# A change to a kernel

A Trainium2 kernel in raw Bass. Each change is traced through the code before it is run; then its result is given, and at the end why.

## The inputs

From the reference program:

~~~python
kernel_name = 'mk_gps_d2_gnn_r16_dc8b11'
~~~

The reference program's inputs, by name, type and shape:

~~~text
x: float32 [6250, 256]
src: int32 [106250]
dst: int32 [106250]
edge_attr_4: float32 [106250, 4]
edge_attr_8: float32 [106250, 8]
node_vec1: float32 [6250, 1]
L0_gnn_W: float32 [256, 256]
L0_gnn_att_src: float32 [4, 64]
L0_gnn_att_dst: float32 [4, 64]
L0_gnn_bias: float32 [256]
L0_mix_w_qkv: float32 [256, 768]
L0_mix_b_qkv: float32 [768]
L0_mix_kln_g: float32 [32]
L0_mix_kln_b: float32 [32]
L0_mix_vln_g: float32 [32]
L0_mix_vln_b: float32 [32]
L0_mix_w1: float32 [256, 256]
L0_mix_b1: float32 [256]
L0_mix_w2: float32 [256, 256]
L0_mix_b2: float32 [256]
L0_ffn_Wr: float32 [256, 8]
L0_ffn_br: float32 [8]
L0_ffn_W1: float32 [8, 256, 512]
L0_ffn_b1: float32 [8, 512]
L0_ffn_W2: float32 [8, 512, 256]
L0_ffn_b2: float32 [8, 256]
L0_ffn_gamma: float32 [256]
L0_ffn_beta: float32 [256]
L1_gnn_sc_w0: float32 [64, 64]
L1_gnn_sc_w1: float32 [64, 64]
L1_gnn_lin1_w0: float32 [64, 64]
L1_gnn_lin1_w1: float32 [64, 64]
L1_gnn_fc_w1: float32 [8, 64]
L1_gnn_fc_w2: float32 [64, 256]
L1_gnn_lin2_w00: float32 [64, 64]
L1_gnn_lin2_w01: float32 [64, 64]
L1_gnn_lin2_w10: float32 [64, 64]
L1_gnn_lin2_w11: float32 [64, 64]
L1_mix_Wqkv: float32 [1536, 256]
L1_mix_Wout: float32 [256, 512]
L1_mix_bout: float32 [256]
L1_ffn_attention_mask: float32 [8, 1, 1, 256]
L1_ffn_wr: float32 [256, 1]
L1_ffn_br: float32 [1]
L1_ffn_w1: float32 [256, 1024]
L1_ffn_b1: float32 [1024]
L1_ffn_w2: float32 [1024, 256]
L1_ffn_b2: float32 [256]
~~~

## The kernel

This version passes the check below. Parts that the changes do not touch are left out, as marked.

~~~python
from contextlib import ExitStack, contextmanager
import concourse.bass as bass
from concourse import mybir
F32 = mybir.dt.float32
I32 = mybir.dt.int32
BF16 = mybir.dt.bfloat16
U32 = mybir.dt.uint32
U16 = mybir.dt.uint16
ALU = mybir.AluOpType
ACT = mybir.ActivationFunctionType
AX = mybir.AxisListType
N = 6250
C = 256
R = 125
TILES = N // R
CH = 2 * R
CHUNKS = N // CH
E = 106250
P = 128
# ... lines 20 to 29 left out
NB = 2
QB = FULL // NB
H0, D0 = 4, 64
# ... lines 33 to 42 left out
TAB0 = C + H0
# ... lines 44 to 52 left out
def sweep(eng, n, body, m=2, ahead=1):
    for u in range(m):
        body(u, u % m, u, u)
    blocks = (n - ahead - m) // m
    with eng.Fori(1, blocks + 1) as k:
        for r in range(m):
            body(k * m + r, r, m, m * blocks + m - 1)
    for u in range(m + m * blocks, n):
        body(u, u % m, u, u)
# ... lines 62 to 88 left out
def hold(eng, sem, value):
    eng.wait_ge(sem, value)
    eng.nop(nofuse=True)
# ... lines 92 to 104 left out
        last = nc.vector.tensor_scalar(xn[:, t, :], x[:, t, :], rn[:, t, 0:1], rn[:, t, 1:2], ALU.mult, ALU.add)
    return last
def front0(env, acc, den, iota, adst_all):
    nc, a, sem, ident, ones, stats = (env[k] for k in ("nc", "a", "sem", "ident", "ones", "stats"))
# ... lines 109 to 111 left out
    with ExitStack() as ctx:
        sb = lambda n, s, d=F32: ctx.enter_context(nc.sbuf_tensor("f0_" + n, s, d))
        pb = lambda n, s: ctx.enter_context(nc.psum_tensor("f0_" + n, s, F32))
# ... lines 115 to 118 left out
        xt = sb("xt", [R, 4, 2, C])
# ... lines 120 to 122 left out
        xnT = sb("xnT", [128, 4, 2, CH])
# ... lines 124 to 132 left out
        pT, pH, pX = pb("pT", [128, 2, 512]), pb("pH", [128, 2, 512]), pb("pX", [P, NB, 512])
# ... lines 134 to 138 left out
        s_var, s_rstd, s_rn, s_xn, s_T, s_xnT, s_h, s_hrow = (
# ... lines 140 to 142 left out
        with nc.Block() as block:
            @block.sync
            def _(sp):
                def load(u, s):
                    rows_dma(sp, xt[:, s, :, :], x_v[u], s_x[s])
# ... lines 148 to 151 left out
                def store(u, s):
                    sp.wait_ge(s_xnT, u + 1)
                    sp.dma_start(env["xnT_d"][0][:, :, bass.ds(u * CH, CH)], xnT[:, s, :, :]).then_inc(s_sx[s], 16)
                    sp.wait_ge(s_hrow, 2 * u + 2)
                    rows_dma(sp, tab_v[u], hrow[:, s, :, 0:TAB0], s_st[s])
                def step(u, s, lo, hi):
                    if lo >= 4:
                        sp.wait_ge(s_xn, u - 3)
                    load(u, s)
                    if lo == 3:
                        edges(0, "dst", s_dst)
                        sp.dma_start(tailM[:, :], a["dst"][FULL * GE:E].rearrange("(o e) -> o e", o=1)).then_inc(s_dst, 16)
                    if lo == 5:
                        edges(1, "src", s_src)
                    if lo >= 5:
                        store(u - 5, (s - 5) % 4)
# ... lines 168 to 183 left out
                def step(u, s, lo, hi):
                    hold(pool, s_var, u + 1)
                    nc.gpsimd.tensor_tensor(out=rn[:, s % 2, :, 0], in0=ve[:, s % 2, :], in1=mhalf[:, :], op=ALU.pow)\
                      .then_inc(s_rstd, 1)
                    if hi < 12 or lo == CHUNKS - 1:
                        n = min(lo, 12)
                        end = NPAD if n == 12 else n * ZC + ZC
                        nc.gpsimd.memset(acc[:, :, n * ZC:end], 0.0)
                        nc.gpsimd.memset(den[:, n * ZC:end], 0.0)
# ... lines 193 to 270 left out
            def _(act):
# ... lines 272 to 285 left out
                def normalize(u, s, lo):
# ... lines 287 to 289 left out
                    for t in range(2):
                        last = nc.scalar.activation(xn[:, s % 2, t, :], xt[:, s, t, :], ACT.Identity,
                                                    bias=rn[:, s % 2, t, 1:2], scale=rn[:, s % 2, t, 0:1])
                    last.then_inc(s_xn, 1)
                def turn(u, s, lo):
                    if lo >= 4:
                        hold(act, s_sx[s], (u // 4) * 16)
                    hold(act, s_T, u + 1)
                    nc.scalar.copy(xnT[:, s, :, :], pT[:, s % 2, 0:2 * CH].rearrange("p (k n) -> p k n", k=2))\
                      .then_inc(s_xnT, 1)
# ... lines 300 to 389 left out
def edges0(env, acc, den, pI, adst_all):
    nc, a, sem, ident, ones = (env[k] for k in ("nc", "a", "sem", "ident", "ones"))
    srcI, baseI, g0, g0b = env["srcI"], env["baseI"], env["g0"], env["g0b"]
# ... lines 393 to 395 left out
    with ExitStack() as ctx:
        sb = lambda n, s, d=F32: ctx.enter_context(nc.sbuf_tensor("e0_" + n, s, d))
        pb = lambda n, s: ctx.enter_context(nc.psum_tensor("e0_" + n, s, F32))
# ... lines 399 to 413 left out
        pT = pb("pT", [128, 1024])
        pE = pb("pE", [P, 512])
        pU = pb("pU", [128, 2, 512])
# ... lines 417 to 421 left out
        s_ix, s_oh, s_T, s_ohT, s_E, s_lg, s_ed, s_p, s_ohp, s_acc, s_add = (
# ... lines 423 to 440 left out
        s_blank, s_zd, s_ew, s_kw, s_wo, s_t1, s_tc1 = (
            sem("ahead_" + n) for n in ("blank", "zeros", "weights", "key_weights", "out_weights", "turned", "copied"))
        s_td1 = [sem(f"ahead_stored{i}") for i in range(2)]
        s_am, s_amT, s_am1, s_amr, s_amrc, s_amb, s_dt, s_zp, s_gb, s_ad = (
            sem("tab_" + n) for n in ("max", "T", "max1", "row", "row_copied", "broadcast", "ready", "pad", "self", "store"))
        def one_pass():
            with nc.Block() as block:
                @block.gpsimd
                def _(pool):
                    def step(g, s, lo, hi, k):
                        hold(pool, s_ix, g + 1)
                        for j in range(GT):
                            nc.gpsimd.indirect_dma_start(
                                out=rows[:, s, j, :], out_offset=None, in_=env["tab0"],
                                in_offset=bass.IndirectOffsetOnAxis(ap=ix[:, s, j:j + 1], axis=0))\
                              .then_inc(s_gat[s], 16)
                    blocks(pool, step)
                @block.sync
                def _(sp):
# ... lines 460 to 478 left out
                    def fold_weights():
                        sp.dma_start(w1[:, :, :], a["L0_mix_w1"].rearrange("(k p) n -> p k n", p=128)).then_inc(s_ew, 16)
                        sp.dma_start(b1c[:, :], a["L0_mix_b1"].rearrange("(k p) -> p k", p=128)).then_inc(s_ew, 16)
                        sp.dma_start(gk[:, 0, :], a["L0_mix_kln_g"].rearrange("(o d) -> o d", o=1).broadcast_to([128, HD]))\
                          .then_inc(s_ew, 16)
                        sp.dma_start(gk[:, 1, :], a["L0_mix_kln_b"].rearrange("(o d) -> o d", o=1).broadcast_to([128, HD]))\
                          .then_inc(s_ew, 16)
                        for h in range(4):
                            for i, n in enumerate(("L0_mix_vln_g", "L0_mix_vln_b")):
                                sp.dma_start(gv[HD * h:HD * (h + 1), i:i + 1], a[n].rearrange("(d o) -> d o", o=1))\
                                  .then_inc(s_ew, 16)
                    def query_biases():
                        bq = a["L0_mix_b_qkv"].rearrange("(h s d o) -> h s d o", s=3, d=HD, o=1)
                        for h in range(8):
                            sp.dma_start(bqc[HD * (h % 4):HD * (h % 4 + 1), h // 4:h // 4 + 1], bq[h, 0]).then_inc(s_ew, 16)
                    def edge_mlp():
                        sp.wait_ge(s_zd, 16)
                        for j in range(T1):
                            sp.dma_start(env["ew1_d"][8 * j:8 * j + 8, j // 2, 64 * (j % 2):64 * (j % 2) + 64],
                                         a["L1_gnn_fc_w1"]).then_inc(s_ew, 16)
                        for r in range(2):
                            for i, b in enumerate((0, 3, 2, 1)):
                                sp.dma_start(env["ew2_d"][64 * r:64 * r + 64, 64 * i:64 * i + 64],
                                             a["L1_gnn_fc_w2"][:, 64 * b:64 * b + 64]).then_inc(s_ew, 16)
# ... lines 503 to 510 stand in the diff
                        sp.dma_start(gam[0:R, 0, :], row_bc(a["L0_ffn_gamma"], R)).then_inc(s_ew, 16)
                        sp.dma_start(gam[0:R, 1, :], row_bc(a["L0_ffn_beta"], R)).then_inc(s_ew, 16)
                    def ahead(lo, hi):
                        if lo == SLOTS - 1:
                            blanks()
                            turned_ahead()
                        if lo == LATE:
# ... lines 518 to 524 left out
                        if lo == GROUPS - 1:
                            for i in range(2):
                                sp.wait_ge(s_td1[i], 48)
                            sp.wait_ge(s_ew, 16 * (12 + 8 + T1 + 8 + 7))
# ... lines 529 to 541 left out
                def _(act):
                    def stage(g, s, lo):
                        if lo >= SLOTS:
                            hold(act, s_acc, g - SLOTS + 1)
                        nc.scalar.copy(ix[:, s, :], srcI[:, bass.ds(g * GT, GT)]).then_inc(s_ix, 1)
                    def turn(g, s, lo):
                        if lo >= 2:
                            hold(act, s_E, g - 1)
                        hold(act, s_T, g + 1)
                        nc.scalar.copy(ohT[:, s % 2, :, :],
                                       pT[0:W, 0:P * GT].rearrange("p (j e) -> p j e", e=P))\
                          .then_inc(s_ohT, 1)
                    def store_turned(n):
                        b, k = n // 2, n % 2
                        to = (env["wkv1_d"][:, k, 512 * b:512 * b + 512] if n < 4 else
                              env["woT1_d"][:, 2 * k:2 * k + 2, :].rearrange("p k c -> p (k c)"))
                        act.wait_ge(s_tc1, n + 1)
                        act.dma_start(to, turned1[:, n % 2, :]).then_inc(s_td1[n % 2], 16)
                        if n == 1:
                            act.dma_start(wk1[:, 0, :].rearrange("p (k f) -> p k f", k=2),
                                          a["L1_mix_Wout"].rearrange("(k p) f -> p k f", p=128)).then_inc(s_wo, 16)
                    def step(g, s, lo, hi, k):
# ... lines 564 to 577 left out
                        nc.scalar.activation(p[:, s % 3, :, 0:H0], ee[:, 2 + s % 2, :, :], ACT.Exp).then_inc(s_p, 1)
# ... lines 579 to 742 left out
                def _(pe):
                    def turn(g, s, lo):
                        if lo >= 1:
                            pe.wait_ge(s_ohT, g)
                        hold(pe, s_oh, g + 1)
                        for j in range(GT):
                            last = nc.tensor.transpose(pT[0:W, P * j:P * (j + 1)], oh[:, s, j, :], ident[:, :])
                        last.then_inc(s_T, 1)
# ... lines 751 to 759 left out
                    def sums(g, s, lo):
# ... lines 761 to 763 left out
                        for j in range(GT):
                            for k in range(2):
                                nc.tensor.matmul(pU[:, s % 2, 2 * W * k:2 * W * (k + 1)], rows[:, s, j, 128 * k:128 * k + 128],
                                                 ohp[:, s % 3, j, 2 * k:2 * k + 2, :], start=j + k == 0, stop=j == GT - 1,
                                                 skip_group_check=True)
# ... lines 769 to 807 left out
                            nc.tensor.matmul(pS[:, 0:260], env["zeros"][0:1, :],
                                             env["zeros"][0:1, 0:65].unsqueeze(1).broadcast_to([1, 4, 65]), start=True,
                                             stop=False, skip_group_check=True).then_inc(s_kv, 1)
                            nc.tensor.matmul(pKV[:, :], env["zeros"][0:1, :],
                                             env["zeros"][0:1, :].unsqueeze(1).broadcast_to([1, 4, 128]), start=True,
                                             stop=True).then_inc(s_kv, 1)
# ... lines 814 to 861 left out
        with nc.Block() as block:
# ... lines 863 to 900 left out
            def _(v):
# ... lines 902 to 908 left out
                for g in range(2):
                    last = nc.vector.tensor_scalar(kdiag[:, g, :], ident[:, :], ksum[:, g:g + 1], None, ALU.mult)
# ... lines 911 to 939 left out
                nc.vector.tensor_copy(m1[:, :, :], pU[:, :, 0:C]).then_inc(s_f["mc"], 1)
                v.wait_ge(s_f["g"], 1)
                nc.vector.tensor_tensor(out=g0[:, :, :], in0=pG[:, :, 0:C], in1=w1[:, :, :], op=ALU.add)
                nc.vector.tensor_tensor(out=g0b[:, :], in0=pQ[:, 0, 0:2], in1=b1c[:, :], op=ALU.add)
                v.drain()
def row_bc(ap, parts):
    return ap.rearrange("(o n) -> o n", o=1).broadcast_to([parts, ap.shape[0]])
def back0(env, acc, den):
    nc, a, sem, ident, ones, stats = (env[k] for k in ("nc", "a", "sem", "ident", "ones", "stats"))
    cv = env["chunk_view"]
    g0, g0b, pself = env["g0"], env["g0b"], env["pself"]
    x_v, tab_v, x1_v = cv(env["x_in"]), cv(env["tab0"]), cv(env["x_d"][0])
    with ExitStack() as ctx:
# ... lines 953 to 964 stand in the diff
        ya = sb("ya", [R, 2, C])
        yb = sb("yb", [R, 2, C])
        xx = sb("xx", [R, 2, 2, C])
        x1 = sb("x1", [R, 2, 2, C])
        xn1 = sb("xn1", [R, 2, 2, C])
# ... lines 970 to 980 stand in the diff
            sem("b0_" + n) for n in ("sums", "U", "H", "gelu", "O", "x1", "var", "rstd", "scales", "xn1", "T", "xT", "den",
                                     "read", "xsum", "xscale", "xx"))
        with nc.Block() as block:
            @block.sync
            def _(sp):
                def load(u, s):
                    rows_dma(sp, xt[:, s, :, :], x_v[u], s_ld[s])
                    rows_dma(sp, ht[:, s, :, :], tab_v[u], s_ld[s])
                    sp.dma_start(xnT[:, s, :, :], env["xnT_d"][0][:, :, bass.ds(u * CH, CH)]).then_inc(s_ld[s], 16)
# ... lines 990 to 1008 stand in the diff
                    sp.wait_ge(s_sx[i], 16 * n)
            @block.scalar
            def _(act):
                def pick(u, s, lo):
                    if lo >= 2:
# ... lines 1014 to 1031 stand in the diff
                                                    bias=rn[:, s, t, 1:2], scale=rn[:, s, t, 0:1])
                    last.then_inc(s_xn1, 1)
# ... lines 1034 to 1063 stand in the diff
                pool.drain()
                def step(u, s, lo, hi):
                    hold(pool, s_var, u + 1)
                    nc.gpsimd.tensor_tensor(out=rn[:, s, :, 0], in0=ve[:, :], in1=mhalf[:, :], op=ALU.pow)\
                      .then_inc(s_rstd, 1)
                sweep(pool, CHUNKS, step)
            @block.vector
            def _(v):
                def scales(u, s, lo):
# ... lines 1073 to 1101 stand in the diff
                    nc.vector.tensor_tensor(out=yb[:, :, :], in0=ya[:, :, :],
                                            in1=pU[:, s, :].rearrange("p (t c) -> p t c", t=2), op=ALU.add)
                    v.drain().then_inc(s_rd, 1)
                    if lo >= 1:
                        finish(u - 1, 1 - s)
                    nc.vector.tensor_tensor(
                        out=ya[:, :, :].rearrange("p t (h c) -> p t h c", h=H0),
                        in0=yb[:, :, :].rearrange("p t (h c) -> p t h c", h=H0),
                        in1=dn[:, :, :].unsqueeze(3).broadcast_to([R, 2, H0, D0]), op=ALU.mult)
                    v.drain()
                    v.wait_ge(s_xx, u + 1)
                    nc.vector.tensor_tensor(out=yb[:, :, :], in0=ya[:, :, :], in1=xx[:, s, :, :], op=ALU.add)
                    v.drain()
                    v.wait_ge(s_O, u + 1)
                    if lo >= 2:
                        v.wait_ge(s_xn1, u - 1)
                        v.wait_ge(s_st[s], (u // 2) * 32)
                    nc.vector.tensor_tensor(out=x1[:, s, :, :], in0=yb[:, :, :],
# ... lines 1120 to 1134 stand in the diff
                    for t in range(2):
# ... lines 1136 to 1154 stand in the diff
                    if lo >= 1:
                        pe.wait_ge(s_xT, u)
                    for k in range(2):
                        for t in range(2):
# ... lines 1159 to 1192 stand in the diff
    x1_v, x2_v = cv(env["x_d"][0]), cv(env["x_d"][1])
    NF = 2 * F0 // 128
    with ExitStack() as ctx:
        sb = lambda n, s, d=F32: ctx.enter_context(nc.sbuf_tensor("m_" + n, s, d))
        pb = lambda n, s: ctx.enter_context(nc.psum_tensor("m_" + n, s, F32))
        w1 = sb("w1", [128, 2, 2, F0])
        w2 = sb("w2", [128, NF, C])
        b1 = sb("b1", [128, NF])
# ... lines 1201 to 1206 left out
        xnT = sb("xnT", [128, 4, 2, CH])
# ... lines 1208 to 1217 left out
        xT = sb("xT", [128, 2, 2, CH])
        pH, pO, pT = pb("pH", [128, NF // 2, 512]), pb("pO", [R, 512]), pb("pT", [128, 512])
# ... lines 1220 to 1229 left out
        lin, trow, bout = env["g0"][:, :, 0:128], sb("trow", [R, 2, 2, C]), sb("bout", [R, C])
# ... lines 1231 to 1245 left out
        s_ld = [sem(f"m_load{i}") for i in range(4)]
        s_st = [sem("m_store0"), sem("m_store1")]
        s_sx = [sem("m_storeT0"), sem("m_storeT1")]
        s_H, s_g, s_O, s_Or, s_x2, s_var, s_rstd, s_xn2, s_T, s_xT = (
            sem("m_" + n) for n in ("H", "gelu", "O", "Oread", "x2", "var", "rstd", "xn2", "T", "xT"))
        with nc.Block() as block:
            @block.sync
            def _(sp):
                def load(u, s):
                    rows_dma(sp, x1[:, s, :, :], x1_v[u], s_ld[s])
                    sp.dma_start(xnT[:, s, :, :], env["xnT_d"][1][:, :, bass.ds(u * CH, CH)]).then_inc(s_ld[s], 16)
# ... lines 1257 to 1300 left out
                def store(u, s):
                    sp.wait_ge(s_x2, u + 1)
                    rows_dma(sp, x2_v[u], xo[:, s, :, :], s_st[s])
                    sp.wait_ge(s_xT, u + 1)
                    sp.dma_start(env["xnT_d"][2][:, :, bass.ds(u * CH, CH)], xT[:, s, :, :]).then_inc(s_sx[s], 16)
# ... lines 1306 to 1336 left out
            def _(act):
# ... lines 1338 to 1348 left out
                def turn(u, s, lo):
                    if lo >= 2:
                        hold(act, s_sx[s], (u // 2) * 16)
                        hold(act, s_Y, u - 1)
                    hold(act, s_T, u + 1)
                    nc.scalar.copy(xT[:, s, :, :], pT[:, 0:2 * CH].rearrange("p (k n) -> p k n", k=2)).then_inc(s_xT, 1)
                def step(u, s, lo, hi):
                    if lo >= 2:
                        hold(act, s_O, u - 1)
                    for f in range(NF):
                        if f % 2 == 0:
                            hold(act, s_H, NF // 2 * u + f // 2 + 1)
                        x = nc.scalar.activation(hT[:, s % 2, f, :], pH[:, f // 2, (f % 2) * CH:(f % 2 + 1) * CH], ACT.Gelu,
                                                 bias=b1[:, f:f + 1])
# ... lines 1363 to 1543 left out
                    last = nc.tensor.matmul(pO[0:1, 0:E8], env["x1sum"][:, k:k + 1], wr[:, k, :], start=k == 0, stop=k == 1)
# ... lines 1545 to 1584 left out
                def turn(u, s, lo):
                    pe.wait_ge(s_xn2, u + 1)
                    if lo >= 1:
                        pe.wait_ge(s_xT, u)
                    for k in range(2):
                        for t in range(2):
                            last = nc.tensor.transpose(pT[:, k * CH + t * R:k * CH + t * R + R],
                                                       xn2[:, s, t, 128 * k:128 * k + 128], ident[0:R, 0:R])
                    last.then_inc(s_T, 1)
# ... lines 1594 to 1624 left out
def edges1(env, z):
    nc, a, sem, ident = (env[k] for k in ("nc", "a", "sem", "ident"))
    srcI, baseI = env["srcI"], env["baseI"]
    PAIRS = T1 // 2
# ... lines 1629 to 1631 left out
        sb = lambda n, s, d=F32: ctx.enter_context(nc.sbuf_tensor("e1_" + n, s, d))
        pb = lambda n, s: ctx.enter_context(nc.psum_tensor("e1_" + n, s, F32))
# ... lines 1634 to 1638 left out
        w1, w2 = env["e1_w1"], env["e1_w2"]
# ... lines 1640 to 1649 left out
        pH = pb("pH", [128, 512])
        pT = pH[0:8 * T1, P * PAIRS:P * (PAIRS + 1)]
        pW, pU, pKV, pS = pb("pW", [P, 4, 512]), pb("pU", [128, 512]), pb("pKV", [128, 512]), pb("pS", [128, 512])
# ... lines 1653 to 1660 left out
        s_ix, s_T, s_esT, s_F, s_h, s_W, s_msg, s_eq, s_oh, s_acc, s_us, s_flip, s_add = (
            sem("e1_" + n) for n in ("ix", "T", "esT", "F", "silu", "W", "msg", "equal", "oh", "acc", "copied", "flip",
                                     "added"))
# ... lines 1664 to 1686 left out
                    def step(g, r, lo, hi, c):
                        hold(pool, s_ix, g + 1)
                        for j in range(T1):
                            nc.gpsimd.indirect_dma_start(
                                out=rows[:, r % PER, j, :], out_offset=None, in_=env["tab1"],
                                in_offset=bass.IndirectOffsetOnAxis(ap=ix[:, r % PER, j:j + 1], axis=0))\
                              .then_inc(s_gat[r % PER], 16)
# ... lines 1694 to 1878 left out
                    def front(g, s, lo, c):
                        if lo >= 1:
                            pe.wait_ge(s_h, g)
                        hold(pe, s_es[s], (c + 1) * 32)
                        nc.tensor.transpose(pT, es[:, s, :, :].rearrange("p j f -> p (j f)"), ident[:, :])\
                          .then_inc(s_T, 1)
# ... lines 1885 to 1965 left out
                            nc.tensor.matmul(pS[:, :], env["zeros"][0:1, :],
                                             env["zeros"][0:1, :].unsqueeze(1).broadcast_to([1, 4, 128]), start=True, stop=False,
                                             skip_group_check=True)
# ... lines 1969 to 2000 left out
    nc, a, sem, ident, stats, attr = (env[k] for k in ("nc", "a", "sem", "ident", "stats", "attr"))
# ... lines 2002 to 2005 left out
        sb = lambda n, s, d=F32: ctx.enter_context(nc.sbuf_tensor("b1_" + n, s, d))
        pb = lambda n, s: ctx.enter_context(nc.psum_tensor("b1_" + n, s, F32))
        sc_w, lin2, wr, br = (env["b1_" + n] for n in ("sc", "lin2", "wr", "br"))
        xt = sb("xt", [R, 3, 2, C])
        xnT = sb("xnT", [128, 3, 2, CH])
# ... lines 2011 to 2020 left out
        s_ld = [sem(f"b1_load{i}") for i in range(3)]
# ... lines 2022 to 2027 left out
                def load(u, s):
                    rows_dma(sp, xt[:, s, :, :], x2_v[u], s_ld[s])
                    sp.dma_start(xnT[:, s, :, :], env["xnT_d"][2][:, :, bass.ds(u * CH, CH)]).then_inc(s_ld[s], 16)
                def store(u, s):
                    sp.wait_ge(s_y, u + 1)
                    rows_dma(sp, out_v[u], yy[:, s, :, :], s_st[s])
                    sp.wait_ge(s_w, u + 1)
                    rows_dma(sp, xn_v[u], xn[:, s, :, :], s_st[s])
                def step(u, r, lo, hi):
                    if lo >= 3:
                        sp.wait_ge(s_x3, u - 2)
                        sp.wait_ge(s_A, u - 2)
                    load(u, r % 3)
                    if lo >= 3:
                        store(u - 3, (r + 1) % 2)
# ... lines 2043 to 2051 left out
                def step(u, s, lo, hi):
                    hold(pool, s_var, u + 1)
                    nc.gpsimd.tensor_tensor(out=rn[:, s, 0, :], in0=ve[:, :], in1=mhalf[:, :], op=ALU.pow)\
                      .then_inc(s_rstd, 1)
# ... lines 2056 to 2058 left out
                def pick(u, s, lo):
                    if lo >= 2:
                        hold(act, s_A, u - 1)
                    nc.scalar.copy(zs[:, s, :, :], z[:, :, bass.ds(u * CH, CH)]).then_inc(s_zs, 1)
# ... lines 2063 to 2086 left out
                def step(u, r, lo, hi):
                    s = r % 2
                    if lo == 0:
                        pick(0, 0, 0)
                    if hi <= CHUNKS - 2:
                        pick(u + 1, 1 - s, lo + 1)
                    gated(u, s, lo)
                    if lo >= 1:
                        normalize(u - 1, 1 - s, lo - 1)
                    if lo == CHUNKS - 1:
                        normalize(u, s, lo)
# ... lines 2098 to 2143 left out
                            nc.tensor.matmul(pB[:, s, t * C:t * C + C], xnT[:, q, k, tt], env["g0"][:, k, :],
                                             start=k == 0, stop=k == 1)
# ... lines 2146 to 2160 left out
                def step(u, r, lo, hi):
                    products(u, r, lo)
                sweep(pe, CHUNKS, step, 6)
def ffn1(env):
    nc, a, sem, ident, ones, wsel = (env[k] for k in ("nc", "a", "sem", "ident", "ones", "wsel"))
    NF = F1 // 128
# ... lines 2167 to 2174 left out
    with ExitStack() as ctx:
        sb = lambda n, s, d=F32: ctx.enter_context(nc.sbuf_tensor("o_" + n, s, d))
        pb = lambda n, s: ctx.enter_context(nc.psum_tensor("o_" + n, s, F32))
        w1 = sb("w1", [128, 2, F1])
        w2 = sb("w2", [128, NF, C])
        b1 = sb("b1", [128, NF])
        b2 = sb("b2", [R, C])
        onesB, before, beforeB = sb("onesB", [R, R], BF16), sb("before", [R, R]), sb("beforeB", [R, R], BF16)
# ... lines 2183 to 2195 left out
        both = sb("both", [R, 2, TILES], BF16)
# ... lines 2197 to 2213 left out
        xnT = sb("xnT", [128, 2, 2, CH])
# ... lines 2215 to 2218 left out
        pH, pO, pS = pb("pH", [128, NF // 2, 512]), pb("pO", [R, 2, 512]), pb("pS", [128, 512])
        pT = pb("pT", [128, 512])
# ... lines 2221 to 2224 left out
        s_T, s_xT, s_H, s_g, s_O, s_y, s_o = (sem("o_" + n) for n in ("T", "xT", "H", "gelu", "O", "y", "out"))
# ... lines 2226 to 2333 left out
        with nc.Block() as block:
# ... lines 2335 to 2395 left out
            def _(act):
# ... lines 2397 to 2404 left out
                def inputs(u):
                    if u >= 2:
                        act.wait_ge(s_H, (u - 1) * (NF // 2))
                    act.wait_ge(s_T, u + 1)
                    n = R * tiles(u)
                    nc.scalar.copy(xnT[:, u % 2, :, 0:n],
                                   pT[:, 0:2 * CH].rearrange("p (k n) -> p k n", k=2)[:, :, 0:n]).then_inc(s_xT, 1)
# ... lines 2412 to 2426 left out
            def _(pe):
# ... lines 2428 to 2437 left out
                nc.tensor.matmul(pS[0:R, 0:2 * TILES], totb[:, :], triB[:, 0:2 * TILES], start=False, stop=True,
                                 skip_group_check=True)
# ... lines 2440 to 2451 left out
                def turn(u):
                    if u >= 1:
                        pe.wait_ge(s_xT, u)
                    pe.wait_ge(s_xg[u % 2], 16 * sum(tiles(i) for i in range(u % 2, u + 1, 2)))
                    for k in range(2):
                        for t in range(tiles(u)):
                            last = nc.tensor.transpose(pT[:, k * CH + t * R:k * CH + t * R + R],
                                                       xg[:, u % 4, t, 128 * k:128 * k + 128], ident[0:R, 0:R])
                    last.then_inc(s_T, 1)
                def hidden(u):
                    pe.wait_ge(s_xT, u + 1)
                    n = R * tiles(u)
                    for f in range(NF):
                        if f % 2 == 0 and u >= 1:
                            pe.wait_ge(s_g, NF // 2 * (u - 1) + f // 2 + 1)
# ... lines 2467 to 2470 left out
                        if f % 2:
                            last.then_inc(s_H, 1)
# ... lines 2473 to 2475 left out
                for u in range(UNITS):
# ... lines 2477 to 2480 left out
                    for t in range(tiles(u)):
                        for f in range(NF):
                            if t == 0 and f % 2 == 0:
                                pe.wait_ge(s_g, NF // 2 * u + f // 2 + 1)
# ... lines 2485 to 2488 left out
                    last.then_inc(s_O, 1)
            @block.vector
            def _(v):
                select(v)
                v.wait_ge(s_w, 64)
                for u in range(UNITS):
# ... lines 2495 to 2498 left out
                    v.wait_ge(s_O, u + 1)
# ... lines 2500 to 2515 left out
def phase(env):
    nc, used = env["nc"], []
    with ExitStack() as ctx:
        def sem(name):
            used.append(ctx.enter_context(nc.semaphore(name)))
            return used[-1]
        env["sem"] = sem
# ... lines 2523 to 2528 left out
def gps_kernel(nc, a, out):
# ... lines 2530 to 2533 left out
    with nc.allow_non_contiguous_dma(reason="bias columns and rows of a strided weight"), ExitStack() as ctx:
        sb = lambda n, s, d=F32: ctx.enter_context(nc.sbuf_tensor(n, s, d))
        env = dict(
            nc=nc, a=a, chunk_view=chunk_view, x_in=a["x"], out=out,
            tab0=dram("tab0", (N, TAB0)),
            dst_tab=dram("dst_tab", (NPAD, 24), BF16),
            tab1=dram("tab1", (N, C)),
            xnT_d=[dram(f"xnT{i}", (128, 2, N)) for i in range(3)],
# ... lines 2542 to 2546 left out
            ident=sb("ident", [128, 128]), ones=sb("ones", [128, 128]), zeros=sb("zeros", [1, 128]),
# ... lines 2548 to 2550 left out
            g0=sb("mix0_g", [128, 2, C]), g0b=sb("mix0_b", [128, 2]),
            pself=sb("pself", [R, TILES, H0]),
            x1sum=sb("x1sum", [128, 2]), wsel=sb("wsel", [R, TILES]),
# ... lines 2554 to 2557 left out
        env["s_rows"] = [ctx.enter_context(nc.semaphore(f"edge_rows{i}")) for i in range(SLOTS)]
        ident, ones, zeros = env["ident"], env["ones"], env["zeros"]
        with phase(env):
            s_zero = env["sem"]("const_zeroed")
            with nc.Block() as block:
                @block.gpsimd
                def _(pool):
                    nc.gpsimd.memset(ident[:, :], 0.0).then_inc(s_zero, 1)
                    nc.gpsimd.memset(ones[:, :], 1.0)
                    nc.gpsimd.memset(zeros[:, :], 0.0)
                    pool.wait_ge(s_zero, 1)
                    nc.gpsimd.affine_select(out=ident[:, :], in_=ident[:, :], compare_op=ALU.not_equal, fill=1.0,
                                            base=0, pattern=[[-1, 128]], channel_multiplier=1)
                    pool.drain()
        with ExitStack() as first:
# ... lines 2573 to 2579 stand in the diff
                edges0(env, acc, den, pI, adst_all)
            with phase(env):
                back0(env, acc, den)
        with ExitStack() as second:
            z = second.enter_context(nc.sbuf_tensor("sum1", [128, 4, NPAD], F32))
            for name, shape in (("b1_sc", [128, 2, 128]), ("b1_lin2", [128, 2, 64]), ("b1_br", [R, 1]),
                                ("e1_w1", [8 * T1, T1 // 2, 128]), ("e1_w2", [128, C])):
                env[name] = second.enter_context(nc.sbuf_tensor(name, shape, F32))
# ... lines 2588 to 2597 left out
def kernel(**inputs):
# ... lines 2599 to 2603 left out
    for name, value in inputs.items():
# ... lines 2605 to 2613 left out
~~~

## The check

Each version is built for the chip and then run in the instruction-level simulator with its race detector on. The run must end, and the outputs must be finite and agree with the reference within bounds. A version can fail by a data race, a semaphore race, a deadlock, NaN or inf, wrong values, a read of memory that it has not written, or a refusal by the build. The simulator fills memory that was never written with NaN and refuses most reads of bytes that still belong to an earlier tile.

## Change 1, to the kernel above

~~~diff
--- before.py
+++ after.py
@@ -503,8 +503,8 @@
                     def next_stages():
                         w2, crow = env["b0_w2"], env["b0_crow"]
                         sp.dma_start(w2[:, :, :], a["L0_mix_w2"].rearrange("(k p) n -> p k n", p=128)).then_inc(s_ew, 16)
-                        sp.dma_start(crow[:, 2, :], row_bc(a["L0_gnn_bias"], 1)).then_inc(s_ew, 16)
-                        sp.dma_start(crow[:, 3, :], row_bc(a["L0_mix_b2"], 1)).then_inc(s_ew, 16)
+                        sp.dma_start(crow[:, 2, :], row_bc(a["L0_gnn_bias"], 3)).then_inc(s_ew, 16)
+                        sp.dma_start(crow[:, 3, :], row_bc(a["L0_mix_b2"], 3)).then_inc(s_ew, 16)
                         wr, br, gam = env["m_wr"], env["m_br"], env["m_gam"]
                         sp.dma_start(wr[:, :, :], a["L0_ffn_Wr"].rearrange("(k p) n -> p k n", p=128)).then_inc(s_ew, 16)
                         sp.dma_start(br[:, :], row_bc(a["L0_ffn_br"], 1)).then_inc(s_ew, 16)
@@ -953,12 +953,12 @@
         sb = lambda n, s, d=F32: ctx.enter_context(nc.sbuf_tensor("b0_" + n, s, d))
         pb = lambda n, s: ctx.enter_context(nc.psum_tensor("b0_" + n, s, F32))
         w2, crow = env["b0_w2"], env["b0_crow"]
-        xt = sb("xt", [R, 2, 2, C])
-        ht = sb("ht", [R, 2, 2, TAB0])
-        xnT = sb("xnT", [128, 2, 2, CH])
+        xt = sb("xt", [R, 4, 2, C])
+        ht = sb("ht", [R, 4, 2, TAB0])
+        xnT = sb("xnT", [128, 4, 2, CH])
         us = sb("us", [128, 2, 2, CH])
         ds_ = sb("ds", [H0, 2, CH])
-        gT = sb("gT", [128, 2, CH])
+        gT = sb("gT", [128, 2, 2, CH])
         dn = sb("dn", [R, 2, H0])
         sc_all = sb("sc_all", [R, TILES, 2])
         sc = sb("sc", [R, 2, 2, 2])
@@ -970,11 +970,11 @@
         bn, mv, ve, rn, mhalf = (sb("bn", [R, 2, 6]), sb("mv", [R, 2, 2, 2]), sb("ve", [R, 2]), sb("rn", [R, 2, 2, 2]),
                                  sb("mhalf", [R, 2]))
         xT = sb("xT", [128, 2, 2, CH])
-        pU, pN, pH, pO, pT = (pb("pU", [R, 2, 512]), pb("pN", [R, 512]), pb("pH", [128, 512]), pb("pO", [R, 2, 512]),
-                              pb("pT", [128, 512]))
-        pSum = pb("pSum", [128, 512])
+        pU, pH, pO, pT = (pb("pU", [R, 2, 512]), pb("pH", [128, 2, 512]), pb("pO", [R, 2, 512]), pb("pT", [128, 512]))
+        cpart, crow3, ones3 = sb("cpart", [3, 3, C], BF16), sb("crow3", [3, 2, C], BF16), sb("ones3", [3, R], BF16)
+        xsum = sb("xsum", [128, 2, 2])
         s_z = sem("b0_consts")
-        s_ld = [sem("b0_load0"), sem("b0_load1")]
+        s_ld = [sem(f"b0_load{i}") for i in range(4)]
         s_st = [sem("b0_store0"), sem("b0_store1")]
         s_sx = [sem("b0_storeT0"), sem("b0_storeT1")]
         s_us, s_U, s_H, s_g, s_O, s_x1, s_var, s_rstd, s_rn, s_xn1, s_T, s_xT, s_dn, s_rd, s_sum, s_sc, s_xx = (
@@ -990,19 +990,22 @@
                 def store(u, s):
                     sp.wait_ge(s_x1, u + 1)
                     rows_dma(sp, x1_v[u], x1[:, s, :, :], s_st[s])
+                def store_turned(u, s):
                     sp.wait_ge(s_xT, u + 1)
                     sp.dma_start(env["xnT_d"][1][:, :, bass.ds(u * CH, CH)], xT[:, s, :, :]).then_inc(s_sx[s], 16)
                 def step(u, s, lo, hi):
-                    if lo >= 2:
-                        sp.wait_ge(s_xx, u - 1)
-                        sp.wait_ge(s_rd, u - 1)
-                        sp.wait_ge(s_H, u - 1)
-                    load(u, s % 2)
-                    if lo >= 3:
-                        store(u - 3, (s + 1) % 2)
+                    if lo >= 4:
+                        sp.wait_ge(s_xx, u - 3)
+                        sp.wait_ge(s_rd, u - 3)
+                        sp.wait_ge(s_H, u - 3)
+                    load(u, s)
+                    if lo >= 4:
+                        store(u - 4, s % 2)
+                        store_turned(u - 4, s % 2)
                 sweep(sp, CHUNKS, step, 4)
-                for u in range(CHUNKS - 3, CHUNKS):
+                for u in range(CHUNKS - 4, CHUNKS):
                     store(u, u % 2)
+                    store_turned(u, u % 2)
                 for i in range(2):
                     n = (CHUNKS + 1 - i) // 2
                     sp.wait_ge(s_st[i], 32 * n)
@@ -1014,18 +1017,26 @@
                         hold(act, s_U, u - 1)
                     nc.scalar.copy(us[:, s, :, :], acc[:, :, bass.ds(u * CH, CH)])
                     nc.scalar.copy(ds_[:, s, :], den[:, bass.ds(u * CH, CH)]).then_inc(s_us, 1)
-                def inputs(u, s, lo):
-                    hold(act, s_ld[s], (u // 2 + 1) * 80)
+                def gelu(u, s, lo):
+                    if lo >= 2:
+                        hold(act, s_O, u - 1)
+                    hold(act, s_H, u + 1)
+                    for f in range(2):
+                        last = nc.scalar.activation(gT[:, s, f, :], pH[:, s, f * CH:(f + 1) * CH], ACT.Gelu,
+                                                    bias=g0b[:, f:f + 1])
+                    last.then_inc(s_g, 1)
+                def inputs(u, q, s, lo):
+                    hold(act, s_ld[q], (u // 4 + 1) * 80)
                     if lo >= 2:
                         hold(act, s_x1, u - 1)
                     hold(act, s_sc, u + 1)
                     for t in range(2):
-                        last = nc.scalar.activation(xx[:, s, t, :], xt[:, s, t, :], ACT.Identity,
+                        last = nc.scalar.activation(xx[:, s, t, :], xt[:, q, t, :], ACT.Identity,
                                                     bias=sc[:, s, t, 1:2], scale=sc[:, s, t, 0:1])
                     last.then_inc(s_xx, 1)
                 def normalize(u, s, lo):
                     if lo >= 2:
-                        hold(act, s_sum, u - 1)
+                        hold(act, s_T, u - 1)
                     hold(act, s_rn, u + 1)
                     for t in range(2):
                         last = nc.scalar.activation(xn1[:, s, t, :], x1[:, s, t, :], ACT.Identity,
@@ -1034,30 +1045,33 @@
                 def turn(u, s, lo):
                     if lo >= 2:
                         hold(act, s_sx[s], (u // 2) * 16)
+                        hold(act, s_sum, u - 1)
                     hold(act, s_T, u + 1)
-                    nc.scalar.copy(xT[:, s, :, :], pT[:, 0:2 * CH].rearrange("p (k n) -> p k n", k=2)).then_inc(s_xT, 1)
-                def step(u, s, lo, hi):
+                    for k in range(2):
+                        last = nc.scalar.activation(xT[:, s, k, :], pT[:, k * CH:k * CH + CH], ACT.Copy,
+                                                    accum_out=xsum[:, s, k:k + 1])
+                    last.then_inc(s_xT, 1)
+                def step(u, r, lo, hi):
+                    s, n = r % 2, (r + 1) % 4
                     if lo == 0:
-                        pick(0, 0, 0)
-                        inputs(0, 0, 0)
+                        for i in range(2):
+                            pick(i, i, i)
+                        gelu(0, 0, 0)
+                        inputs(0, 0, 0, 0)
+                    if lo >= 2:
+                        turn(u - 2, s, lo - 2)
+                    if hi <= CHUNKS - 3:
+                        pick(u + 2, s, lo + 2)
                     if hi <= CHUNKS - 2:
-                        pick(u + 1, 1 - s, lo + 1)
-                    if lo >= 1:
-                        hold(act, s_O, u)
-                    hold(act, s_H, u + 1)
-                    for f in range(2):
-                        last = nc.scalar.activation(gT[:, f, :], pH[:, f * CH:(f + 1) * CH], ACT.Gelu, bias=g0b[:, f:f + 1])
-                    last.then_inc(s_g, 1)
+                        gelu(u + 1, 1 - s, lo + 1)
+                        inputs(u + 1, n, 1 - s, lo + 1)
                     if lo >= 1:
                         normalize(u - 1, 1 - s, lo - 1)
-                    if hi <= CHUNKS - 2:
-                        inputs(u + 1, 1 - s, lo + 1)
-                    if lo >= 1:
-                        turn(u - 1, 1 - s, lo - 1)
                     if lo == CHUNKS - 1:
+                        turn(u - 1, 1 - s, lo)
                         normalize(u, s, lo)
                         turn(u, s, lo)
-                sweep(act, CHUNKS, step)
+                sweep(act, CHUNKS, step, 4, 2)
             @block.gpsimd
             def _(pool):
                 nc.gpsimd.memset(mhalf[:, :], -0.5)
@@ -1073,29 +1087,53 @@
                     if lo >= 2:
                         v.wait_ge(s_xx, u - 1)
                     nc.vector.tensor_copy(sc[:, s, :, :], sc_all[:, bass.ds(u * 2, 2), :]).then_inc(s_sc, 1)
+                def summed(u, s):
+                    v.wait_ge(s_xT, u + 1)
+                    nc.vector.tensor_tensor(out=env["x1sum"][:, :], in0=env["x1sum"][:, :], in1=xsum[:, s, :], op=ALU.add)\
+                      .then_inc(s_sum, 1)
                 def finish(u, s):
                     v.wait_ge(s_rstd, u + 1)
                     nc.vector.scalar_tensor_tensor(out=rn[:, s, :, 1], in0=mv[:, s, :, 0], scalar=-1.0,
                                                    in1=rn[:, s, :, 0], op0=ALU.mult, op1=ALU.mult).then_inc(s_rn, 1)
                     v.drain()
                     nc.vector.tensor_copy(stats[:, bass.ds(u * 2, 2), :], rn[:, s, :, :])
-                def step(u, s, lo, hi):
+                def step(u, q, lo, hi):
+                    s = q % 2
                     if lo == 0:
                         nc.vector.tensor_scalar(sc_all[:, :, 0], stats[:, :, 0], 1.0, None, ALU.add)
                         nc.vector.tensor_copy(sc_all[:, :, 1], stats[:, :, 1])
+                        v.drain()
+                        scales(0, 0, 0)
+                        nc.vector.tensor_copy(ones3[:, :], ones[0:3, 0:R])
+                        nc.vector.memset(env["x1sum"][:, :], 0.0)
+                        nc.vector.tensor_tensor(out=crow[:, 0, :], in0=crow[:, 2, :], in1=crow[:, 3, :], op=ALU.add)
+                        v.drain()
+                        for i in range(3):
+                            nc.vector.tensor_copy(cpart[:, i, :], crow[:, i, :])
+                            v.drain()
+                            if i < 2:
+                                nc.vector.tensor_tensor(out=crow[:, i + 1, :], in0=crow[:, i, :], in1=cpart[:, i, :],
+                                                        op=ALU.subtract)
+                                v.drain()
+                        nc.vector.tensor_scalar(crow[:, 3, :], cpart[:, 0, :], ident[0:3, 0:1], None, ALU.mult)
+                        v.drain()
+                        nc.vector.scalar_tensor_tensor(out=crow[:, 0, :], in0=cpart[:, 1, :], scalar=ident[0:3, 1:2],
+                                                       in1=crow[:, 3, :], op0=ALU.mult, op1=ALU.add)
+                        v.drain()
                         for t in range(2):
-                            nc.vector.tensor_tensor(out=crow[:, t, :], in0=crow[:, 2, :], in1=crow[:, 3, :], op=ALU.add)
+                            nc.vector.scalar_tensor_tensor(out=crow3[:, t, :], in0=cpart[:, 2, :], scalar=ident[0:3, 2:3],
+                                                           in1=crow[:, 0, :], op0=ALU.mult, op1=ALU.add)
                         v.drain().then_inc(s_z, 1)
-                        scales(0, 0, 0)
                     if hi <= CHUNKS - 2:
                         scales(u + 1, 1 - s, lo + 1)
-                    v.wait_ge(s_ld[s], (u // 2 + 1) * 80)
+                    v.wait_ge(s_ld[q], (u // 4 + 1) * 80)
                     v.wait_ge(s_U, u + 1)
-                    nc.vector.tensor_tensor(out=dn[:, :, :], in0=pN[:, 0:2 * H0].rearrange("p (t h) -> p t h", t=2),
+                    v.wait_ge(s_g, u + 1)
+                    nc.vector.tensor_tensor(out=dn[:, :, :], in0=pH[0:R, s, 2 * CH:2 * CH + 2 * H0].rearrange("p (t h) -> p t h", t=2),
                                             in1=pself[:, bass.ds(u * 2, 2), :], op=ALU.add).then_inc(s_dn, 1)
                     nc.vector.tensor_tensor(
                         out=ya[:, :, :].rearrange("p t (h c) -> p t h c", h=H0),
-                        in0=ht[:, s, :, 0:C].rearrange("p t (h c) -> p t h c", h=H0),
+                        in0=ht[:, q, :, 0:C].rearrange("p t (h c) -> p t h c", h=H0),
                         in1=pself[:, bass.ds(u * 2, 2), :].unsqueeze(3).broadcast_to([R, 2, H0, D0]), op=ALU.mult)
                     v.drain()
                     nc.vector.reciprocal(dn[:, :, :], dn[:, :, :])
@@ -1120,15 +1158,19 @@
                                             in1=pO[:, s, :].rearrange("p (t c) -> p t c", t=2), op=ALU.add)
                     v.drain().then_inc(s_x1, 1)
                     ln_stats(nc, v, x1[:, s, :, :], bn, mv[:, s, :, :], ve, s_var)
+                    if lo >= 2:
+                        summed(u - 2, s)
                     if lo == CHUNKS - 1:
                         finish(u, s)
-                        v.wait_ge(s_sum, CHUNKS)
-                        nc.vector.tensor_copy(env["x1sum"][:, :], pSum[:, 0:2])
                         v.drain()
-                sweep(v, CHUNKS, step)
+                        summed(u - 1, 1 - s)
+                        v.drain()
+                        summed(u, s)
+                        v.drain()
+                sweep(v, CHUNKS, step, 4)
             @block.tensor
             def _(pe):
-                def front(u, s, lo):
+                def front(u, q, s, lo):
                     pe.wait_ge(s_us, u + 1)
                     if lo >= 2:
                         pe.wait_ge(s_rd, u - 1)
@@ -1136,19 +1178,18 @@
                         for k in range(2):
                             nc.tensor.transpose(pU[:, s, t * C + 128 * k:t * C + 128 * k + 128],
                                                 us[:, s, k, t * R:t * R + R], ident[:, :])
-                    if lo >= 1:
-                        hold(pe, s_dn, u)
+                    if lo >= 2:
+                        pe.wait_ge(s_g, u - 1)
+                        hold(pe, s_dn, u - 1)
                     for t in range(2):
-                        last = nc.tensor.transpose(pN[:, t * H0:t * H0 + H0], ds_[:, s, t * R:t * R + R],
-                                                   ident[0:H0, 0:H0])
+                        n = 2 * CH + t * H0
+                        last = nc.tensor.transpose(pH[0:R, s, n:n + H0], ds_[:, s, t * R:t * R + R], ident[0:H0, 0:H0])
                     last.then_inc(s_U, 1)
-                    pe.wait_ge(s_ld[s], (u // 2 + 1) * 80)
-                    if lo >= 1:
-                        pe.wait_ge(s_g, u)
+                    pe.wait_ge(s_ld[q], (u // 4 + 1) * 80)
                     for f in range(2):
                         for k in range(2):
-                            last = nc.tensor.matmul(pH[:, f * CH:(f + 1) * CH], g0[:, k, 128 * f:128 * f + 128],
-                                                    xnT[:, s, k, :], start=k == 0, stop=k == 1)
+                            last = nc.tensor.matmul(pH[:, s, f * CH:(f + 1) * CH], g0[:, k, 128 * f:128 * f + 128],
+                                                    xnT[:, q, k, :], start=k == 0, stop=k == 1)
                     last.then_inc(s_H, 1)
                 def turn(u, s, lo):
                     pe.wait_ge(s_xn1, u + 1)
@@ -1159,34 +1200,29 @@
                             last = nc.tensor.transpose(pT[:, k * CH + t * R:k * CH + t * R + R],
                                                        xn1[:, s, t, 128 * k:128 * k + 128], ident[0:R, 0:R])
                     last.then_inc(s_T, 1)
-                    for k in range(2):
-                        for t in range(2):
-                            last = nc.tensor.matmul(pSum[:, k:k + 1], xn1[:, s, t, 128 * k:128 * k + 128], ones[0:R, 0:1],
-                                                    start=False, stop=False, skip_group_check=True)
-                    last.then_inc(s_sum, 1)
-                def step(u, s, lo, hi):
+                def step(u, r, lo, hi):
+                    s = r % 2
                     if lo == 0:
-                        front(0, 0, 0)
+                        front(0, 0, 0, 0)
+                    if hi <= CHUNKS - 2:
+                        front(u + 1, (r + 1) % 4, 1 - s, lo + 1)
+                    if lo == 0:
                         pe.wait_ge(s_z, 1)
                     if lo >= 2:
                         pe.wait_ge(s_x1, u - 1)
-                    nc.tensor.matmul(pO[:, s, :], ones[0:1, 0:R], crow[:, 0:2, :].rearrange("o t c -> o (t c)"), start=True,
+                    nc.tensor.matmul(pO[:, s, :], ones3[:, :], crow3[:, :, :].rearrange("o t c -> o (t c)"), start=True,
                                      stop=False, skip_group_check=True)
                     pe.wait_ge(s_g, u + 1)
                     for t in range(2):
                         for f in range(2):
-                            last = nc.tensor.matmul(pO[:, s, t * C:(t + 1) * C], gT[:, f, t * R:t * R + R], w2[:, f, :],
+                            last = nc.tensor.matmul(pO[:, s, t * C:(t + 1) * C], gT[:, s, f, t * R:t * R + R], w2[:, f, :],
                                                     start=False, stop=t == 1 and f == 1, skip_group_check=True)
                     last.then_inc(s_O, 1)
-                    if hi <= CHUNKS - 2:
-                        front(u + 1, 1 - s, lo + 1)
                     if lo >= 1:
                         turn(u - 1, 1 - s, lo - 1)
                     if lo == CHUNKS - 1:
                         turn(u, s, lo)
-                nc.tensor.matmul(pSum[:, 0:2], env["zeros"][0:1, 0:128], env["zeros"][0:1, 0:2], start=True, stop=False,
-                                 skip_group_check=True)
-                sweep(pe, CHUNKS, step)
+                sweep(pe, CHUNKS, step, 4)
 def ffn0(env, z):
     nc, a, sem, ident, ones, stats = (env[k] for k in ("nc", "a", "sem", "ident", "ones", "stats"))
     cv = env["chunk_view"]
@@ -2573,7 +2609,7 @@
             acc = first.enter_context(nc.sbuf_tensor("sum0", [128, 2, NPAD], F32))
             den = first.enter_context(nc.sbuf_tensor("den0", [H0, NPAD], F32))
             env["b0_w2"] = first.enter_context(nc.sbuf_tensor("b0_w2", [128, 2, C], F32))
-            env["b0_crow"] = first.enter_context(nc.sbuf_tensor("b0_crow", [1, 4, C], F32))
+            env["b0_crow"] = first.enter_context(nc.sbuf_tensor("b0_crow", [3, 4, C], F32))
             with phase(env), nc.psum_tensor("window0", [P, 512], F32) as pI, \
                     nc.sbuf_tensor("dst_logits", [R, TILES, 8], F32) as adst_all:
                 front0(env, acc, den, pI[:, 0:W], adst_all)
~~~

### Trace

1. The hunks in order.
 - `next_stages`: the DMAs into `crow[:, 2, :]` and `crow[:, 3, :]` now carry 3 rows.
 - Buffers: `xt`, `ht`, `xnT` get 4 slots and `gT` gets 2. `pN` and `pSum` go, `pH` becomes 2 banks, and `cpart`, `crow3`, `ones3`, `xsum` and four `s_ld` are new.
 - SP: loads run 4 ahead. Both stores are for chunk u-4.
 - ACT: `gelu` is split out, `turn` lags by 2 and has `accum_out`, and the sweep is (4, 2).
 - DVE: bias split into three bf16 parts, `summed`, and `dn` read from `pH`.
 - PE: `front(u+1)` precedes O(u), the denominator goes to `pH` columns 500.., and the sum matmuls are gone.
 - The `b0_crow` tensor becomes `[3, 4, C]`.

2. Trips, with CHUNKS = 25. For m=4, ahead=1, blocks = 20//4 = 5: the loop covers 4..23 with hi=23, and 24 is unrolled. `hi <= CHUNKS - 2` is 23, so `front` and `scales` reach 24. For ACT (4, 2), blocks = 19//4 = 4: the loop covers 4..19 with hi=19, then 20..24. `pick(u+2)` stops at u=22, giving 24, and `gelu(u+1)` stops at u=23. Every chunk is covered once.

3. Space. PSUM: `pU` 2, `pH` 2, `pO` 2, `pT` 1 make 7 banks, against 8 before. SBUF growth per partition: 4096 + 4160 + 4000 + 2000 + 1536 + 1024 + 250 + 16, about 17 KB. The printed back0 buffers come to nearly 60 KB, and `acc` and `den` to about 75 KB. The full total cannot be formed, but the printed part is far from 208 KiB.

4. Is the 3-row bias right? `s_ew` still receives 7 increments from `next_stages`, matching `16 * (12 + 8 + T1 + 8 + 7)`. Each of the 3 partitions holds b in `crow[:, 0]`. The i loop gives cpart0 = bf16(b), crow1 = b - cpart0, cpart1, crow2, cpart2. Overwriting `crow[:, 2]` at i=1 comes after its read and a drain. The `ident` columns then select part p on partition p, so `crow3` row p is part p. `ones3` times `crow3` with K=3 sums the three parts and gives b to about fp32 precision. Output is `[125, 512]`, one bank. Every dependent DVE pair has a drain between, and PE is held by `pe.wait_ge(s_z, 1)`. BF16 operands are legal for PE, and all start at partition 0.

5. The denominator shares the bank of H(u). Columns are 500..507 of 512, so they are disjoint from 0..499. H's `start=k == 0` clears written bits but, as the Trainium skill's PSUM page states, not data, so the transposed values remain. Could DVE read bank s while PE writes H(u)? `v.wait_ge(s_g, u + 1)` comes first; `s_g` follows `hold(act, s_H, u + 1)`, so PE and ACT are both finished there. The next writer, front(u+2), waits `s_g` >= u+1 and `s_dn` >= u+1. No collision on that bank.

6. Load slots. load(u) reuses chunk u-4's slot. `s_xx` >= u-3 frees `xt`, `s_rd` >= u-3 frees `ht` and `s_H` >= u-3 frees `xnT`. ACT, DVE and PE each passed their `s_ld[q]` wait of chunk u-4 before those increments, so no two loads on one semaphore overlap. Chunk 4 waits for (4//4+1)*80 = 160, which is two loads.

7. Double buffers.
 - `gT[s]`: `s_O` >= u-1 covers O(u-2).
 - `us` and `ds_`: `s_U` >= u-1 covers both transposes of front(u-2), as the increment is on the last.
 - `pU`: `s_rd` >= u-1. `pO`: `s_x1` >= u-1.
 - `xx`: `s_x1` >= u-1 comes after DVE's read.
 - `xn1`: the sum matmuls were its other reader and are gone, so `s_T` >= u-1 suffices.
 - `xsum[s]` and `xT[s]`: `s_sum` >= u-1 and `s_sx[s]`.
 - `pT`: turn(u) on PE waits `s_xT` >= u.

8. Does `rn` still hold? Pool writes `rn[s]` for u after `s_var` >= u+1, and DVE before that waited `s_xn1` >= u-1, so normalize(u-2) had read it.

9. The sum. `pT` columns k*250.. hold feature k*128+p over 250 rows, so `accum_out` on `[128, 250]` gives what the two ones-matmuls gave. `s_xT` sits on the second activation, and ACT is a strict FIFO. `x1sum` is zeroed under the preamble drains; successive `summed` calls have drains between, in the last step too.

10. Deadlock, first trips. ACT does pick 0 and 1, gelu(0) (needs front(0)), inputs(0) (needs scales(0), early in DVE step 0), pick(2) (`s_U` >= 1) and gelu(1) (needs front(1), in PE step 0 ahead of `s_z`). DVE step 0 needs `s_g` >= 1, then O(0): all available. DVE step 2 waits `s_st[0]` >= 32, from store(0) in SP step 4, which needs only `s_xx`, `s_rd`, `s_H` and `s_x1` >= 1.

11. Middle trip u. DVE before `finish(u-1)` needs gelu(u), in ACT step u-1. ACT step u-1 needs `s_T` for chunk u-3, front(u), `s_x1` >= u-1, scales(u) and `finish(u-2)`, all from DVE or PE step u-1 or earlier. DVE then needs store(u-2), in SP step u+2. The preceding SP item store_turned(u-3) needs turn(u-3), in ACT step u-1. `summed(u-2)` needs turn(u-2), the first item of ACT step u, whose PE turn(u-2) is in PE step u-1. PE step u's front(u+1) needs `pick(u+1)` (ACT step u-1) and `s_rd` >= u (DVE step u-1). No cycle.

12. Last trip. ACT 24: turn(22), normalize(23), turn(23, slot 1), normalize(24), turn(24). DVE: summed(22), finish(24), summed(23), summed(24). turn(23) wants `s_sx[1]` >= 176, eleven odd stores up to 21, and `s_sum` >= 22. turn(24) wants `s_sx[0]` >= 192, twelve even stores up to 22. SP's tail does 21..24 in order, with 21 and 22 not depending on those turns. normalize(24) needs finish(24), which follows summed(22), already fed by turn(22). Everything ends. The final counts of 13 and 12 match.

13. Weighing. No fault was found. The riskiest new access is the DVE read of `pH[0:R, s, 500:508]` in the bank of H, closed by `v.wait_ge(s_g, u + 1)`. What remains is the builder's treatment of `ACT.Copy` with `accum_out`, on which the printed lines give no objection. The forecast is a pass.

Verdict before the run: it passes the check (chance of passing: 84 in 100).

### Result

The version passed the check. It also gave the right result on a Trainium2 chip.

## Why change 1 passed

A near version failed with a data race:

~~~text
PsumBankConflict: PSUM bank conflict (core 0): DVE READ(b0_pN) and the earlier PE WRITE(b0_pN) both use PSUM bank 2, partitions 0-31, and nothing orders them: the earlier instruction is PE instruction #4826 and engine DVE is only synchronized with PE instructions through #4816.
Prior Instruction I-6603 :  PE Matmult out=[dt.float32@b0_pN_set+12:[[512, 125], [1, 4]]] in=[dt.float32@ident_set:[[128, 4], [1, 4]], dt.float32@b0_ds_set+375:[[500, 4], [1, 125]]] start_tensor_calc=True stop_tensor_calc=True is_transpose=True tile_size=(32, 128) tile_position=(0, 0)  update:S[b0_U]++1
[cut]
~~~

From that version to this one:

~~~diff
--- before.py
+++ after.py
@@ -971,6 +971,5 @@
                                  sb("mhalf", [R, 2]))
         xT = sb("xT", [128, 2, 2, CH])
-        pU, pN, pH, pO, pT = (pb("pU", [R, 2, 512]), pb("pN", [R, 512]), pb("pH", [128, 2, 512]), pb("pO", [R, 2, 512]),
-                              pb("pT", [128, 512]))
+        pU, pH, pO, pT = (pb("pU", [R, 2, 512]), pb("pH", [128, 2, 512]), pb("pO", [R, 2, 512]), pb("pT", [128, 512]))
         cpart, crow3, ones3 = sb("cpart", [3, 3, C], BF16), sb("crow3", [3, 2, C], BF16), sb("ones3", [3, R], BF16)
         xsum = sb("xsum", [128, 2, 2])
@@ -1130,5 +1129,6 @@
                     v.wait_ge(s_ld[q], (u // 4 + 1) * 80)
                     v.wait_ge(s_U, u + 1)
-                    nc.vector.tensor_tensor(out=dn[:, :, :], in0=pN[:, 2 * H0 * s:2 * H0 * s + 2 * H0].rearrange("p (t h) -> p t h", t=2),
+                    v.wait_ge(s_g, u + 1)
+                    nc.vector.tensor_tensor(out=dn[:, :, :], in0=pH[0:R, s, 2 * CH:2 * CH + 2 * H0].rearrange("p (t h) -> p t h", t=2),
                                             in1=pself[:, bass.ds(u * 2, 2), :], op=ALU.add).then_inc(s_dn, 1)
                     nc.vector.tensor_tensor(
@@ -1180,12 +1180,11 @@
                                                 us[:, s, k, t * R:t * R + R], ident[:, :])
                     if lo >= 2:
+                        pe.wait_ge(s_g, u - 1)
                         hold(pe, s_dn, u - 1)
                     for t in range(2):
-                        n = H0 * (2 * s + t)
-                        last = nc.tensor.transpose(pN[:, n:n + H0], ds_[:, s, t * R:t * R + R], ident[0:H0, 0:H0])
+                        n = 2 * CH + t * H0
+                        last = nc.tensor.transpose(pH[0:R, s, n:n + H0], ds_[:, s, t * R:t * R + R], ident[0:H0, 0:H0])
                     last.then_inc(s_U, 1)
                     pe.wait_ge(s_ld[q], (u // 4 + 1) * 80)
-                    if lo >= 2:
-                        pe.wait_ge(s_g, u - 1)
                     for f in range(2):
                         for k in range(2):
~~~

The weakest place is the denominator, which DVE reads from a PSUM bank that PE also fills. The near version kept both slots in the single bank of `pN`. Its PE waited only for `hold(pe, s_dn, u - 1)` from chunk 2 on, which frees the same slot but says nothing of the other slot's read.

The message names the PE transpose at `pN` offset 12. With `n = H0 * (2 * s + t)` that is s=1, t=1, and `ds_` offset 375 agrees (250 + 125). The DVE read is likely that of slot 0, one chunk earlier. The columns are disjoint but the bank is the same. By the skill's PSUM page, PE and DVE accesses to one bank and quadrant collide whatever the columns. The older kernel also had one `pN`, protected by `hold(pe, s_dn, u)` from chunk 1 on.

Here chunk u's denominator lies in bank s of `pH`, so front(u+1) writes the other bank. H(u) follows the transposes into bank s and gelu(u) reads it. `v.wait_ge(s_g, u + 1)` puts the DVE read after both. front(u+2) waits for `s_g` and `s_dn` at u+1 before writing that bank. H's `start` clears written bits, not the data in columns 500 to 507.

The trace in hindsight. The forecast was right. Step 5 decided it: it followed the shared bank through PE, ACT and DVE and named both the `s_g` wait and the two waits before the next write. One slip, in step 1: "four `s_ld` are new"; two existed already and two were added. The other counts hold on recount: blocks 5 and 4, seven banks against eight, 17,082 bytes of growth, 176 and 192, final 13 and 12. Step 3's `acc` and `den` size rests on NPAD, and step 6's 80 per load on `rows_dma`; both are left out. The pass settles the doubt about `ACT.Copy` with `accum_out`.

To carry over. When double buffering moves a PSUM result into a shared bank or loosens a wait from one chunk back to two, check every pair of engines by bank and quadrant, not by column, including the neighbouring chunk's writes.
